# A change to a kernel

A Trainium2 kernel in raw Bass. Each change is traced through the code before it is run; then its result is given, and at the end why.

## The inputs

The reference program's inputs, by name, type and shape:

~~~text
x: float32 [3125, 128]
src: int32 [100000]
dst: int32 [100000]
edge_attr_32: float32 [100000, 32]
edge_type_8: int32 [100000]
edge_weight: float32 [100000]
L0_gnn_weight: float32 [128, 128]
L0_gnn_bias: float32 [128]
L0_gnn_bn_gamma: float32 [128]
L0_gnn_bn_beta: float32 [128]
L1_gnn_weight: float32 [8, 128, 128]
L2_gnn_att: float32 [8, 32]
L3_gnn_Wq: float32 [128, 128]
L3_gnn_bq: float32 [128]
L3_gnn_Wk: float32 [128, 128]
L3_gnn_bk: float32 [128]
L3_gnn_Wv: float32 [128, 128]
L3_gnn_bv: float32 [128]
L3_gnn_We: float32 [32, 8]
L3_gnn_be: float32 [8]
L3_gnn_Wo: float32 [128, 128]
L3_gnn_bo: float32 [128]
~~~

## The kernel

This version passes the check below. Parts that the changes do not touch are left out, as marked.

~~~python
import concourse.bass as bass
from concourse import mybir
from contextlib import ExitStack
F32 = mybir.dt.float32
BF16 = mybir.dt.bfloat16
I32 = mybir.dt.int32
ALU = mybir.AluOpType
ACT = mybir.ActivationFunctionType
AXX = mybir.AxisListType.X
ENG = mybir.EngineType
P = 128
N = 3125
F = 128
E = 100000
EF = 32
NREL = 8
HEADS = 8
HD = F // HEADS
NB = -(-N // P)
NBX = NB + 1
NLAST = N - (NB - 1) * P
NLAST16 = 48
EP = 125
EP16 = 112
EC = E // EP
REC = 16
# ... lines 27 to 29 left out
BODY = 16
QUAD = 4
HALF = 8
T = -(-(E // P + 1 + NB) // BODY) * BODY
BODIES = T // BODY
FL = P + 1
CE = BODIES * FL
# ... lines 37 to 41 left out
ATT_ROUNDS = EC // ATT // ATT_STEPS
GROUPS = P * EC // P
# ... lines 44 to 50 stand in the diff
NQ_FULL = T_FULL // QUAD
NH_FULL = T_FULL // HALF
RING = 6
# ... lines 54 to 60 stand in the diff
AHEAD = 3
ROUNDS = T // SPAN
CHUNKS = SPAN // BODY
# ... lines 64 to 69 stand in the diff
SET_AT = 4
# ... lines 71 to 78 stand in the diff
    with ctx:
        def sb(name, shape, dt=F32):
            return ctx.enter_context(nc.sbuf_tensor(name, shape, dt))
        def sem(name):
            return ctx.enter_context(nc.semaphore(name))
        def dram(name, shape, dt=F32):
            return nc.dram_tensor(name, shape, dt, kind="Internal").ap()
        rec = dram("rec", [P * EC, REC])
# ... lines 87 to 92 stand in the diff
        work = sb("work", [P, T * REC])
        scores = sb("scores", [P, T * HEADS])
        flags = sb("flags", [P, CE + 1], BF16)
        X = sb("X", [P, NB, F])
        nodes = sb("nodes", [P, NBX, F])
        acc = sb("acc", [P, NBX, F + HEADS])
        arena = sb("arena", [P, AHEAD * HALF * P + 5 * T])
        dst_local = sb("dst_local", [P, T + BODY])
        block_lo = sb("block_lo", [P, T])
        maps = sb("maps", [P, T], I32)
        idx_a = sb("idx_a", [P, T + BODY], I32)
# ... lines 104 to 106 left out
        node_no_i = sb("node_no_i", [P, 1], I32)
        node_no = sb("node_no", [P, 1])
        ones = sb("ones", [P, P])
        lower = sb("lower", [P, P])
        iota = sb("iota", [P, P])
# ... lines 112 to 128 left out
        cum = sb("cum", [P, 2, 28])
# ... lines 130 to 148 stand in the diff
        bn = sb("bn", [P, 4, F])
# ... lines 150 to 152 left out
        banks = ctx.enter_context(nc.psum_tensor("banks", [P, 8, QUAD * P], F32))
        psA = banks[:, 0:4, :].rearrange("p b (a c) -> p (b a) c", c=256)
# ... lines 155 to 157 left out
        N_OH = AHEAD * HALF * P
        onehot = arena[:, 0:N_OH].rearrange("p (a b c) -> p a b c", a=AHEAD, c=P)
        fields = arena[:, N_OH:N_OH + 5 * T].rearrange("p (a t) -> p a t", a=5)
        onehot_t = onehot[:, 2, :, :].rearrange("p (a b) c -> p a b c", b=QUAD)
        flat_acc_0 = acc[:, :, :].rearrange("p b f -> p (b f)")
        recs = work[:, 0:EC * REC].rearrange("p (c w) -> p c w", w=REC)
        H = work[:, 0:NB * F].rearrange("p (b f) -> p b f", f=F)
# ... lines 165 to 174 stand in the diff
        oht0 = SPAN * MSG + AHEAD * HALF
# ... lines 176 to 181 stand in the diff
        row_ring = work[:, 0:SPAN * F].rearrange("p (s w) -> p s w", w=F)
        gat_ring = work[:, 0:SPAN * (F + HEADS)].rearrange("p (s w) -> p s w", w=F + HEADS)
# ... lines 184 to 234 left out
        base_ps = psA[:, 2:4, :].rearrange("p a (b c) -> p (a b) c", c=P)
        ident = ident_w[:, HEADS:HEADS + P]
# ... lines 237 to 249 left out
        def rep(ap, n):
            return ap.rearrange("p (o k) -> p o k", o=1).to_broadcast([ap.shape[0], n, ap.shape[1]])
        def blocks_of(engine, row, first, n, top=NB):
            _, regs = nc.values_load_multi_w_load_instructions(
                maps[row:row + 1, bass.ds(first, n)], engines=[engine], min_val=0, max_val=top,
                skip_runtime_bounds_check_because="the tile map points to blocks 0 to NB")
            return regs
# ... lines 257 to 266 left out
        iota_set = sem("iota_set")
# ... lines 268 to 274 left out
        base_mm = sem("base_mm")
# ... lines 276 to 285 left out
        map_col = sem("map_col")
# ... lines 287 to 289 left out
        gap_out = sem("gap_out")
        tail_out = sem("tail_out")
# ... lines 292 to 295 left out
        quad_out = [sem(f"quad_out{i}") for i in range(QUADS)]
        quad_in = [sem(f"quad_in{i}") for i in range(QUADS)]
        msg_in = [sem(f"msg_in{i}") for i in range(RING)]
        oh_rdy = sem("oh_rdy")
        tr_done = sem("tr_done")
        oht_rdy = sem("oht_rdy")
# ... lines 302 to 307 stand in the diff
        added = sem("added")
# ... lines 309 to 345 left out
        tab_out = [sem(f"tab_out{i}") for i in range(TABS)]
        msgs_done = sem("msgs_done")
        bn_in = sem("bn_in")
        bn_mm = sem("bn_mm")
        bn_var = sem("bn_var")
# ... lines 351 to 370 stand in the diff
            def round_(g):
# ... lines 372 to 395 left out
        def field_out(copy, engine, i):
            engine.wait_ge(group_t, i + 1)
            k = min(P, T - (i // 4) * P)
            ts = slice((i // 4) * P, (i // 4) * P + k)
            ps = psT[:, i % 2, :, 0:k]
            if i % 4 == 0:
                ins = copy(fields[:, 0:4, ts], ps)
            elif i % 4 == 1:
                ins = copy(fields[:, 4, ts], ps[:, 0, :])
            else:
# ... lines 406 to 411 stand in the diff
            return psA[:, 4 * (b % 2):4 * (b % 2) + 4, :].rearrange("p a b -> p (a b)")
        @block.sync
        def _(sp):
            def edge_rows(dst, name, done):
                for rows in (slice(0, EP16), slice(EP16, EP)):
                    sp.dma_start(dst[rows, :], a[name].rearrange("(p c) -> p c", c=EC)[rows, :]).then_inc(done, 16)
            sp.wait_ge(pads_set, 1)
            edge_rows(dst_i, "dst", edges_in)
            edge_rows(src_i, "src", edges_in)
            sp.wait_ge(pads_set, 3)
# ... lines 422 to 435 left out
            sp.wait_ge(recs_set, 1)
            sp.dma_start(rec.rearrange("(p c) w -> p (c w)", c=EC), work[:, 0:EC * REC]).then_inc(rec_out, 16)
            sp.wait_ge(rec_out, 16)
            sp.wait_ge(flag_set, 1)
            unsorted = sp.value_load(flag[0:1, 0:1], min_val=0, max_val=1)
            with sp.If(unsorted):
                sp.wait_ge(so_pass, 1)
                sp.dma_start(work[:, 0:EC * REC], rec2.rearrange("(p c) w -> p (c w)", c=EC)).then_inc(so_in, 16)
# ... lines 444 to 458 stand in the diff
                sp.wait_ge(h_out_act, b + 1)
                sp.dma_start(rel_table.rearrange("(n r) f -> n (r f)", r=NREL)[b * P:(b + 1) * P, :],
                             rel_stage[:, b % TABS, :]).then_inc(tab_out[b % TABS], 16)
            wait_rows(sp, 2, early[-1])
            wait_rows(sp, 2, late.start)
            sp.dma_start(gat_table.rearrange("(b p) w -> p b w", p=P)[:, :, 0:F], H).then_inc(tab_out[0], 16)
            sp.wait_ge(h_out, 3 * NB)
            sp.dma_start(gat_table.rearrange("(b p) w -> p b w", p=P)[:, :, F:F + HEADS],
                         H2[:, :, 0:HEADS]).then_inc(tab_out[1], 16)
# ... lines 468 to 483 left out
        def _(pool):
# ... lines 485 to 491 left out
            nc.gpsimd.affine_select(out=ident_w[:], in_=ident_w[:], compare_op=ALU.not_equal, fill=1.0,
                                    base=HEADS, pattern=[[-1, P + 2 * HEADS]], channel_multiplier=1)\
# ... lines 494 to 499 left out
            nc.gpsimd.affine_select(out=head_mask[:], in_=head_mask[:], compare_op=ALU.is_ge, fill=0.0,
                                    base=HD - 1, pattern=[[HD, HEADS]], channel_multiplier=-1)\
                .then_inc(iota_set, 1)
            nc.gpsimd.memset(bn[:, :, :], 0.0).then_inc(row_zero, 1)
            pool.wait_ge(work_free, 1)
            pool.wait_ge(h_t, NB)
# ... lines 506 to 512 stand in the diff
                    bounds_check=PLACES - 1, oob_is_err=False).then_inc(gap_out, 16)
            pool.wait_ge(flag_set, 1)
            unsorted = pool.value_load(flag[0:1, 0:1], min_val=0, max_val=1)
            with pool.If(unsorted):
                pool.wait_ge(rec_out, 16)
                for n, target in enumerate((rec2, rec)):
                    pool.wait_ge(so_place, n + 1)
                    c0, s0 = n * 2 * (EC // HALF), n * 16 * HALF * (EC // HALF)
                    with pool.Fori(0, EC // HALF) as g:
                        nc.gpsimd.tensor_copy(sort_rec, recs[:, bass.ds(g * HALF, HALF), :]).then_inc(so_copy, 1)
# ... lines 523 to 525 left out
                        pool.sem_inc(pool_turns, 1)
                        for j in range(HALF):
                            nc.gpsimd.indirect_dma_start(
                                target, bass.IndirectOffsetOnAxis(ap=idx_ring[:, j:j + 1], axis=0),
                                sort_rec[:, j, :], None, bounds_check=P * EC - 1, oob_is_err=False)\
                                .then_inc(so_sent, 16)
# ... lines 532 to 538 stand in the diff
                k = min(P, T - c * P)
                nc.gpsimd.indirect_dma_start(
# ... lines 541 to 552 stand in the diff
                        msg_ring[:, t % SPAN, :], None).then_inc(quad_out[q % QUADS], 16)
# ... lines 554 to 559 stand in the diff
            for q in range(NQ_FULL):
                if q >= QUADS:
                    pool.wait_ge(agg, at_agg["1"] + QUAD * (q + 1) - SPAN)
                for t in range(QUAD * q, QUAD * (q + 1)):
                    nc.gpsimd.indirect_dma_start(
                        row_ring[:, t % SPAN, :], None, rel_table,
                        bass.IndirectOffsetOnAxis(ap=idx_b[:, t:t + 1], axis=0)).then_inc(quad_in[q % QUADS], 16)
# ... lines 567 to 582 left out
        def _(act):
# ... lines 584 to 698 left out
            for q in range(NQ_FULL):
                act.wait_ge(tr_done, q + 1)
# ... lines 701 to 706 stand in the diff
            std(2)
# ... lines 708 to 710 left out
            for b in range(NB):
                norm(1, b + 2)
                if b + 1 < NB:
# ... lines 714 to 720 stand in the diff
                if q >= REL_BUFS:
                    act.wait_ge(agg, at_agg["1"] + QUAD * (q - REL_BUFS + 1))
# ... lines 723 to 726 left out
            def together(q):
                act.wait_ge(apart_rdy, q + 1)
                nc.scalar.activation(rel_oh[:, q % REL_BUFS, :, :], rel_oh[:, q % REL_BUFS, :, :], ACT.Relu,
                                     bias=ones[:, 0:1], scale=-1.0).then_inc(oh_rdy, 1)
# ... lines 731 to 734 left out
            for q in range(NQ_FULL):
# ... lines 736 to 738 left out
                at = q - SET_AT - QUAD
# ... lines 740 to 762 left out
        def _(pe):
# ... lines 764 to 809 left out
                def turn(q):
                    pe.wait_ge(oh_rdy, at_oh[ph] + q + 1)
                    for j in range(QUAD):
                        ins = nc.tensor.transpose(psT[:, q % 2, j, :], span_oh[:, q % QUADS, j, :], ident)
                    ins.then_inc(tr_done, 1)
# ... lines 815 to 907 left out
                ins.then_inc(attr_mm, 1)
# ... lines 909 to 927 stand in the diff
            pe.wait_ge(flag_set, 1)
            unsorted = pe.value_load(flag[0:1, 0:1], min_val=0, max_val=1)
            with pe.If(unsorted):
                for n in range(2):
                    pe.wait_ge(so_tot, n + 1)
                    nc.tensor.matmul(psG[:, 1, 0, 0:NKEY], lower[:], tot[:], start=True, stop=False)
                    nc.tensor.matmul(psG[:, 1, 0, 0:NKEY], ones[:], totc[:], start=False, stop=True)\
# ... lines 935 to 949 stand in the diff
                ins.then_inc(map_mm, 1)
# ... lines 951 to 961 left out
            def turn(q):
                pe.wait_ge(oh_rdy, q + 1)
                if q >= DEEP:
                    pe.wait_ge(oht_rdy, q - DEEP + 1)
# ... lines 966 to 990 stand in the diff
                    ins = nc.tensor.matmul(block_sums[:, bass.ds(blocks[HALF * (h % 2) + j], 1), :],
                                           onehot[:, h % AHEAD, j, :], msg_seq[:, h % RING, j, 0:F],
                                           start=False, stop=False)
                ins.then_inc(agg, HALF)
# ... lines 995 to 1023 left out
            for q in range(NQ_FULL):
                if q % QUAD == 0:
                    blocks = blocks_of(ENG.PE, 0, QUAD * q, BODY)
                    if 0 <= q - SET_AT < 4 * SETS:
                        turn_ids((q - SET_AT) // 4)
                    if 0 <= q - END_AT < 20:
                        spread_ends((q - END_AT) // 4)
                pe.wait_ge(oh_rdy, at_oh["1"] + q + 1)
                pe.wait_ge(quad_in[q % QUADS], 16 * QUAD * (q // QUADS + 1))
                for j in range(QUAD):
                    ins = nc.tensor.matmul(block_sums[:, bass.ds(blocks[QUAD * (q % QUAD) + j], 1), :],
                                           rel_oh[:, q % REL_BUFS, j, :], row_ring[:, (QUAD * q + j) % SPAN, :],
                                           start=False, stop=False)
                ins.then_inc(agg, QUAD)
# ... lines 1038 to 1044 left out
        def _(dve):
            V = nc.vector
            def drain():
                dve.drain()
# ... lines 1049 to 1073 left out
            def soft_pass(n, f0, weights, score):
                ph, d0 = f"{n}", (F if f0 == 0 else 0)
# ... lines 1076 to 1119 left out
                def rescales(ch):
                    dve.wait_ge(rescale_exp, ch + (at_chunk[ph] + 1))
                    at = first_local[:, ch:ch + 1]
# ... lines 1123 to 1135 left out
                def add_quad(q, base):
                    dve.wait_ge(agg, q * QUAD + (at_agg[ph] + QUAD))
                    dve.wait_ge(added, q * QUAD + at_added[ph])
                    at = acc[:, bass.ds(base, QUAD), :]
# ... lines 1140 to 1152 left out
                def body(i, k, q, linking):
                    if k:
                        weigh(i, k, q)
                    if 0 <= q - 9 < NQ_FULL:
                        if k == 1:
                            held["bases"] = blocks_of(ENG.DVE, 96, (i - 2) * (QUAD + 1), QUAD, NBX - QUAD)
                            if i > 2:
                                dve.wait_ge(scaled, at_scaled[ph] + 2 * (i - 2))
# ... lines 1161 to 1163 left out
                    if k == 0:
                        weigh(i, k, q)
                    if q < NQ_FULL:
                        dve.wait_ge(got, at_got[ph] + q + 1)
                        dve.wait_ge(quad_in[q % QUADS], 16 * QUAD * (at_in[ph] * quad_turns[q % QUADS] + q // QUADS + 1))
                        score(q, sc_ring[:, i % CHUNKS, QUAD * HEADS * k:QUAD * HEADS * (k + 1)])
                    if linking:
                        pieces[k](i - 1)
                V.memset(carry[:, :], -BIG)
                drain()
                steps(body)
                dve.wait_ge(added, at_added[ph] + T_FULL)
# ... lines 1176 to 1212 left out
            drain()
# ... lines 1214 to 1219 stand in the diff
            wait_rows(dve, 0, early[-1])
# ... lines 1221 to 1231 left out
            for b in range(NBX + 1):
                V.tensor_scalar(unused[b % 2], key, thr[:, b:b + 1], 0.0, ALU.is_lt, ALU.add,
                                accum_out=cum[:, 0, b:b + 1])
                V.tensor_scalar(unused[2 + b % 2], cnt, thr[:, b:b + 1], 0.0, ALU.is_lt, ALU.add,
                                accum_out=cum[:, 1, b:b + 1])
# ... lines 1237 to 1243 stand in the diff
            dve.wait_ge(work_zero, 1)
# ... lines 1245 to 1247 left out
            V.tensor_copy(recs[:, :, T_], typ_i)
# ... lines 1249 to 1262 stand in the diff
            V.tensor_copy(rounded_f[:], rounded[:])
# ... lines 1264 to 1289 stand in the diff
            drain()
            V.tensor_scalar(gap_i[:, 1, :], gap_i[:, 0, :], P - 1, None, ALU.bitwise_and)
            V.tensor_scalar(gap_i[:, 2, :], gap_i[:, 0, :], 7, None, ALU.arith_shift_right)
# ... lines 1293 to 1299 stand in the diff
            V.tensor_scalar(gap_i[:, 0, :], gap[:, 0, :], float(PLACES), None, ALU.add).then_inc(gap_set, 1)
# ... lines 1301 to 1353 left out
            dve.wait_ge(consts_in, 16 * N_CONSTS)
# ... lines 1355 to 1361 stand in the diff
                V.tensor_tensor(map_tmp[0:NBX, :], map_tmp[0:NBX, :], map_tmp2[0:NBX, :], ALU.mult)
                drain()
                V.tensor_scalar(map_rhs[0:NBX, :], map_tmp[0:NBX, :], node_no[0:NBX, :], None, ALU.mult)\
                    .then_inc(map_col, 1)
                dve.wait_ge(map_mm, 2 + m)
                if m == 0:
# ... lines 1368 to 1372 left out
                    for c in range(TC):
# ... lines 1374 to 1379 stand in the diff
                    V.tensor_copy(maps[32 * m:32 * m + 32, cs], ps[32 * m:32 * m + 32, :])
# ... lines 1381 to 1386 left out
                for c in range(2):
                    ps = psA[64:96, 2 * c:2 * c + 2, :].rearrange("p a b -> p (a b)")[:, 0:T // 2]
# ... lines 1389 to 1404 left out
            V.tensor_copy(place_t, fields[:, 4, :])
# ... lines 1406 to 1412 stand in the diff
            V.scalar_tensor_tensor(idx_b[:, 0:T], map_rhs, float(NREL), fields[:, 2, :], ALU.mult, ALU.add)
# ... lines 1414 to 1417 left out
            drain()
# ... lines 1419 to 1425 stand in the diff
            drain()
# ... lines 1427 to 1457 stand in the diff
            dve.wait_ge(oh_rdy, at_oh["0b"])
# ... lines 1459 to 1467 stand in the diff
            V.tensor_scalar(bn[:, 0, :], psG[:, 0, 0, :], 1.0 / N, None, ALU.mult)
# ... lines 1469 to 1474 left out
            V.tensor_scalar(bn[:, 1, :], psG[:, 0, 0, :], 1.0 / N, LN_EPS, ALU.mult, ALU.add).then_inc(bn_var, 1)
# ... lines 1476 to 1485 left out
            drain()
# ... lines 1487 to 1493 stand in the diff
            def widen(m):
                k = min(QUAD, BODIES - QUAD * m)
                V.tensor_copy(scan_in[m % 2][:, 0:k, :].rearrange("p a (t h) -> p (a t) h", h=HEADS),
                              bc(dst_id[:, QUAD * BODY * m:BODY * (QUAD * m + k)], HEADS)).then_inc(ids_wide, 1)
# ... lines 1498 to 1531 left out
            for i in range(5):
                to = ids_row[i // 2][:, (i % 2) * (T // 2):(i % 2 + 1) * (T // 2)] if i < 4 else first_local
# ... lines 1534 to 1598 left out
~~~

## The check

Each version is built for the chip and then run in the instruction-level simulator with its race detector on. The run must end, and the outputs must be finite and agree with the reference within bounds. A version can fail by a data race, a semaphore race, a deadlock, NaN or inf, wrong values, a read of memory that it has not written, or a refusal by the build. The simulator fills memory that was never written with NaN and refuses most reads of bytes that still belong to an earlier tile.

## Change 1, to the kernel above

~~~diff
--- before.py
+++ after.py
@@ -44,7 +44,6 @@
 MG_T = E // P
 TC = -(-T // P)
 MSG = F + 1
-PLACES = P * T
 NQ = T // QUAD
 NH = T // HALF
 T_FULL = -(-(E // P + 1 + NB - 1) // HALF) * HALF
@@ -54,7 +53,7 @@
 SPAN = RING * HALF
 QUADS = SPAN // QUAD
 DEEP = 4
-HOTS = 8
+HOTS = 6
 TURNED = 5
 TURN_AHEAD = 3
 ENDS = 6
@@ -64,6 +63,16 @@
 SETS = -(-BODIES // QUAD)
 N_BASES = BODIES * (QUAD + 1)
 REL_BUFS = 7
+P_CUT = 100
+HALVES_A = -(-(P_CUT * EC // P + NB - 1) // HALF)
+HALVES_B = -(-((E - P_CUT * EC) // P + NB) // HALF)
+TM_A, TM_B = HALVES_A * HALF, HALVES_B * HALF
+TM = TM_A + TM_B
+NQ_A = -(-(P_CUT * EC // P + NB) // QUAD)
+NQ_B = NQ_FULL - NQ_A
+STAGES = 2
+B_COL = 256
+ORDER = [q for a in range(NQ_A) for q in ([a] if a % 4 < 3 or a // 4 >= NQ_B else [a, NQ_A + a // 4])]
 TAIL = NQ_FULL - 8
 TABS = 9
 KV_PARTS = (7, 7, 6, 4, 1)
@@ -71,8 +80,10 @@
 END_AT = SET_AT + 4 * SETS + 4
 N_FIRST = 1 + QUAD
 N_CONSTS = 5 + 7 + 1 + 2 * HEADS
+PLACES = P * TM
+assert P_CUT * EC % P == 0 and HALVES_A % 2 == 0 and sorted(ORDER) == list(range(NQ_FULL)) and B_COL >= BODIES * 5
 assert EP * EC == E and EC % (2 * ATT * ATT_BUFS) == 0 and NB % 2 == 1 and T * REC * 4 <= 56 * 1024
-assert SPAN * 2 * F + QUAD * F + 2 * QUAD * HEADS <= T * REC and SPAN * (F + 1) + AHEAD * HALF + (TURNED + HOTS) * QUAD * F <= T * REC and ROUNDS * SPAN == T and RING % 2 == RING % AHEAD == 0
+assert SPAN * 2 * F + QUAD * F + 2 * QUAD * HEADS <= T * REC and SPAN * (F + 1) + AHEAD * HALF + (TURNED + HOTS) * QUAD * F + STAGES * QUAD * (F + 1) <= T * REC and ROUNDS * SPAN == T and RING % 2 == RING % AHEAD == 0
 assert BODY * HEADS == P and CHUNKS == 3
 def gnn(nc, a, out):
     ctx = ExitStack()
@@ -87,6 +98,7 @@
         rec2 = dram("rec2", [P * EC, REC])
         msgs_all = dram("msgs", [2 * PLACES, MSG])
         msgs = msgs_all[0:PLACES, :]
+        late_msgs = dram("late_msgs", [NQ_B, P, QUAD * MSG])
         rel_table = dram("rel_table", [NB * P * NREL, F])
         gat_table = dram("gat_table", [NB * P, F + HEADS])
         kv_table = dram("kv_table", [NB * P, 2 * F])
@@ -130,19 +142,21 @@
         tot = sb("tot", [P, NKEY])
         totc = sb("totc", [P, NKEY])
         base = sb("base", [P, NKEY])
-        below = sb("below", [NBX, 4])
-        rounded = sb("rounded", [NBX, 3], I32)
-        rounded_f = sb("rounded_f", [NBX, 3])
-        n_tiles = sb("n_tiles", [NBX, 2])
-        first_tile = sb("first_tile", [NBX, 2])
-        end_tile = sb("end_tile", [NBX, 2])
+        below = sb("below", [NBX, 6])
+        rounded = sb("rounded", [NBX, 4], I32)
+        rounded_f = sb("rounded_f", [NBX, 4])
+        n_tiles = sb("n_tiles", [NBX, 3])
+        first_tile = sb("first_tile", [NBX, 3])
+        end_tile = sb("end_tile", [NBX, 3])
         shift = sb("shift", [NBX, 1])
-        bounds = sb("bounds", [NBX, 3])
-        diag = sb("diag", [NBX, 3, NBX])
+        bounds = sb("bounds", [NBX, 6])
+        some = sb("some", [NBX, 1])
+        phase = sb("phase", [P, 2])
+        diag = sb("diag", [NBX, 6, NBX])
         group_f = sb("group_f", [P, TC])
         group_i = sb("group_i", [P, TC], I32)
-        gap = sb("gap", [P, 4, NB])
-        gap_i = sb("gap_i", [P, 3, NB], I32)
+        gap = sb("gap", [P, 4, 2 * NB])
+        gap_i = sb("gap_i", [P, 3, 2 * NB], I32)
         nxt = sb("nxt", [P, 2], I32)
         flag = sb("flag", [P, 1], I32)
         vio = sb("vio", [P, 4])
@@ -165,10 +179,12 @@
         H2 = work[:, NB * F:2 * NB * F].rearrange("p (b f) -> p b f", f=F)
         sc_t = scores[:, :].rearrange("p (t h) -> p t h", h=HEADS)
         msg_ring = work[:, 0:SPAN * MSG].rearrange("p (s w) -> p s w", w=MSG)
-        msg_seq = work[:, 0:SPAN * MSG].rearrange("p (i s f) -> p i s f", i=RING, f=MSG)
+        seq0 = SPAN * MSG + AHEAD * HALF
+        msg_seq = work[:, seq0:seq0 + SPAN * MSG].rearrange("p (i s f) -> p i s f", i=RING, f=MSG)
         group_rows = [work[:, c * P * REC:(c + 1) * P * REC] for c in range(TC - 1)] + [
             attr[:, :, :, :].rearrange("p a b c -> p (a b c)")[:, 0:P * REC]]
         src_lo = flags[:, 0:2 * T].bitcast(F32)
+        src_lo_b = flags[:, 2 * T:2 * T + 2 * TM_B].bitcast(F32)
         src_f = fields[:, 1, :]
         weight = fields[:, 3, :]
         src_local = work[:, SPAN * MSG:SPAN * MSG + AHEAD * HALF]
@@ -176,6 +192,8 @@
         onehot_tq = work[:, oht0:oht0 + TURNED * QUAD * P].rearrange("p (r q c) -> p r q c", q=QUAD, c=P)
         ohq0 = oht0 + TURNED * QUAD * P
         onehot_q = work[:, ohq0:ohq0 + HOTS * QUAD * P].rearrange("p (r q c) -> p r q c", q=QUAD, c=P)
+        stage0 = ohq0 + HOTS * QUAD * P
+        stage = work[:, stage0:stage0 + STAGES * QUAD * MSG].rearrange("p (r s w) -> p r s w", r=STAGES, w=MSG)
         quad_bank = [psA[:, 2 * i:2 * i + 2, :].rearrange("p a (b c) -> p (a b) c", c=P) for i in range(4)]
         ps_turn = [psT[:, 0, :, :], psT[:, 1, :, :], quad_bank[0], quad_bank[1]]
         ps_got = [psG[:, 0, :, :], psG[:, 1, :, :], quad_bank[2], quad_bank[3]]
@@ -302,6 +320,9 @@
         got = sem("got")
         pool_turns = sem("pool_turns")
         quad_rdy = sem("quad_rdy")
+        stage_rdy = sem("stage_rdy")
+        stage_out = [sem(f"stage_out{i}") for i in range(STAGES)]
+        reload_ok = sem("reload_ok")
         prod_rdy = sem("prod_rdy")
         sum_rdy = sem("sum_rdy")
         agg = sem("agg")
@@ -351,20 +372,21 @@
         bn_sd = sem("bn_sd")
         out_done = sem("out_done")
         block = ctx.enter_context(nc.Block())
-        at_agg = {"0b": 0, "1": T_FULL, "2": 2 * T_FULL, "3": 3 * T_FULL}
+        at_agg = {"0b": 0, "1": TM, "2": TM + T_FULL, "3": TM + 2 * T_FULL}
         at_added = {"2": 2 * HALF, "3": T_FULL + 4 * HALF}
-        at_quad = {"0a": 0, "2": NQ_FULL, "3": 2 * NQ_FULL}
-        at_got = at_quad
-        at_oh = {"0a": 0, "0b": NQ_FULL, "1": NQ_FULL + NH_FULL, "2": 2 * NQ_FULL + NH_FULL,
-                 "3": 3 * NQ_FULL + NH_FULL}
-        at_turn = at_quad
-        at_oht = at_quad
+        at_quad = {"2": NQ_A, "3": NQ_A + NQ_FULL}
+        at_got = {"2": NQ_FULL, "3": 2 * NQ_FULL}
+        at_oh = {"0a": 0, "0b": NQ_FULL, "1": NQ_FULL + TM // HALF, "2": 2 * NQ_FULL + TM // HALF,
+                 "3": 3 * NQ_FULL + TM // HALF}
+        at_turn = at_got
+        at_oht = at_got
         quad_turns = [len(range(k, NQ_FULL, QUADS)) for k in range(QUADS)]
         at_in = {"1": 0, "2": 1, "3": 2}
         at_chunk = {"2": 0, "3": BODIES}
         at_scaled = {"2": 0, "3": 2 * (BODIES - 1)}
         squares_at = {"bn": 0}
-        tab_1 = [len(range(i, NB, TABS)) for i in range(TABS)]
+        tab_late = [len(range(i, NQ_B, TABS)) for i in range(TABS)]
+        tab_1 = [len(range(i, NB, TABS)) + tab_late[i] for i in range(TABS)]
         tab_2 = [k + (i < 2) for i, k in enumerate(tab_1)]
         tab_at = {1: tab_1, 2: tab_2, 3: [k + (i < len(KV_PARTS)) for i, k in enumerate(tab_2)]}
         def attr_rounds(engine, start, stop, first, second, steps=range(ATT_STEPS)):
@@ -406,6 +428,13 @@
                 h = 4 * (i % 4 - 2)
                 ins = copy(sc_t[:, ts, h:h + 4].rearrange("p t h -> p h t"), ps)
             ins.then_inc(field_copy[i % 2], 1)
+        def late_wait(engine, q):
+            engine.wait_ge(tab_out[(q - NQ_A) % TABS], 16 * ((q - NQ_A) // TABS + 1))
+        def quad_made(engine, q):
+            if q < NQ_A:
+                engine.wait_ge(quad_rdy, q + 1)
+            else:
+                engine.wait_ge(stage_rdy, q - NQ_A + 1)
         def sum_set(q):
             return QUAD * ((q - TAIL) % 3) if q > TAIL else 0
         def pout(b):
@@ -444,15 +473,25 @@
                 sp.wait_ge(so_pass, 2)
             with sp.Else():
                 sp.nop()
-            msgs_p = msgs.rearrange("(p t) w -> p (t w)", t=T)
+            msgs_p = msgs.rearrange("(p t) w -> p (t w)", t=TM)
             def load_half(first, h):
                 sp.dma_start(msg_seq[:, h, :, :].rearrange("p s w -> p (s w)"),
                              msgs_p[:, bass.ds(first * MSG, HALF * MSG)]).then_inc(msg_in[h], 16)
-            sp.wait_ge(msgs_done, 1)
-            for h in range(RING):
-                load_half(h * HALF, h)
-            for h in range(RING, NH_FULL):
-                sp.wait_ge(agg, at_agg["0b"] + (h - RING + 1) * HALF)
+            for j in range(NQ_B):
+                sp.wait_ge(stage_rdy, j + 1)
+                sp.dma_start(late_msgs[j], stage[:, j % STAGES, :, :].rearrange("p s w -> p (s w)"))\
+                    .then_inc(stage_out[j % STAGES], 16)
+            for i in range(STAGES):
+                sp.wait_ge(stage_out[i], 16 * len(range(i, NQ_B, STAGES)))
+            sp.wait_ge(quad_rdy, NQ_A)
+            sp.wait_ge(reload_ok, 1)
+            for k in range(QUADS):
+                sp.wait_ge(quad_out[k], 16 * QUAD * len(range(k, NQ_A, QUADS)))
+            for h in range(TM // HALF):
+                if h >= RING:
+                    sp.wait_ge(agg, at_agg["0b"] + (h - RING + 1) * HALF)
+                if h == HALVES_A:
+                    sp.wait_ge(msgs_done, 1)
                 load_half(h * HALF, h % RING)
             for b in range(NB):
                 sp.wait_ge(h_out, NB + b + 1)
@@ -506,7 +545,7 @@
             nc.gpsimd.memset(recs[:, :, POS_ + 1:REC], 0.0).then_inc(work_zero, 1)
             pool.wait_ge(row_zero, 1)
             pool.wait_ge(gap_set, 1)
-            for b in range(NB):
+            for b in range(2 * NB):
                 nc.gpsimd.indirect_dma_start(
                     msgs, bass.IndirectOffsetOnAxis(ap=gap_i[:, 0, b:b + 1], axis=0),
                     bn[:, :, :].rearrange("p a f -> p (a f)")[:, 0:MSG], None,
@@ -532,7 +571,7 @@
                         pool.wait_ge(so_sent, g * (16 * HALF) + (s0 + 16 * HALF))
                     pool.sem_inc(so_pass, 1)
             with pool.Else():
-                pool.nop()
+                pool.sem_inc(reload_ok, 1)
             pool.wait_ge(rec_out, 16)
             pool.wait_ge(map_set, 1)
             for c in range(TC):
@@ -541,12 +580,16 @@
                     group_rows[c][0:k, :], None, rec.rearrange("(g e) w -> g (e w)", e=P),
                     bass.IndirectOffsetOnAxis(ap=group_i[0:k, c:c + 1], axis=0),
                     bounds_check=GROUPS - 1, oob_is_err=False).then_inc(group_in[c], 16)
-            pool.wait_ge(gap_out, 16 * NB)
-            pool.dma_start(msgs.rearrange("(p t) w -> p t w", t=T)[:, MG_T:T, :],
-                           rep(bn[:, :, :].rearrange("p a f -> p (a f)")[:, 0:MSG], T - MG_T)).then_inc(tail_out, 16)
-            pool.wait_ge(tail_out, 16)
+            pool.wait_ge(gap_out, 16 * 2 * NB)
+            for first, top in ((P_CUT * EC // P, TM_A), (TM_A + (E - P_CUT * EC) // P, TM)):
+                pool.dma_start(msgs.rearrange("(p t) w -> p t w", t=TM)[:, first:top, :],
+                               rep(bn[:, :, :].rearrange("p a f -> p (a f)")[:, 0:MSG], top - first)).then_inc(tail_out, 16)
+            pool.wait_ge(tail_out, 32)
             for q in range(NQ_FULL):
-                pool.wait_ge(quad_rdy, q + 1)
+                if q < NQ_A:
+                    pool.wait_ge(quad_rdy, q + 1)
+                else:
+                    late_wait(pool, q)
                 for t in range(QUAD * q, QUAD * (q + 1)):
                     nc.gpsimd.indirect_dma_start(
                         msgs_all, bass.IndirectOffsetOnAxis(ap=idx_a[:, t:t + 1], axis=0),
@@ -554,6 +597,7 @@
             for k in range(QUADS):
                 pool.wait_ge(quad_out[k], 16 * QUAD * quad_turns[k])
             pool.sem_inc(msgs_done, 1)
+            pool.sem_inc(reload_ok, 1)
             pool.wait_ge(bn_in, 1)
             for i in range(TABS):
                 pool.wait_ge(tab_out[i], 16 * tab_at[1][i])
@@ -701,6 +745,14 @@
                 if q >= TURNED:
                     act.wait_ge(got, q - TURNED + 1)
                 nc.scalar.activation(onehot_tq[:, q % TURNED, :, :], ps_turn[q % DEEP], ACT.Copy).then_inc(oht_rdy, 1)
+            for q in range(NQ_A, NQ_FULL):
+                j, k = q - NQ_A, QUAD * (q % QUADS)
+                act.wait_ge(stage_out[j % STAGES], 16 * (j // STAGES + 1))
+                if j >= TABS:
+                    act.wait_ge(tab_out[j % TABS], 16 * (j // TABS))
+                act.wait_ge(quad_out[q % QUADS], 16 * QUAD * (q // QUADS))
+                act.dma_start(msg_ring[:, k:k + QUAD, :].rearrange("p s w -> p (s w)"), late_msgs[j])\
+                    .then_inc(tab_out[j % TABS], 16)
             squares(squares_at["bn"])
             act.wait_ge(bn_var, 1)
             nc.scalar.activation(bn[:, 2, :], bn[:, 1, :], ACT.Sqrt).then_inc(bn_sd, 1)
@@ -714,7 +766,7 @@
                     transpose_out(1, b + 1)
                 act.wait_ge(h_mm, NB + b + 1)
                 if b >= TABS:
-                    act.wait_ge(tab_out[b % TABS], 16 * (b // TABS))
+                    act.wait_ge(tab_out[b % TABS], 16 * (b // TABS + tab_late[b % TABS]))
                 nc.scalar.activation(rel_stage[:, b % TABS, 0:512], pout(b)[:, 0:512], ACT.Copy)\
                     .then_inc(h_out_act, 1)
             def apart(q):
@@ -909,19 +961,19 @@
             attr_rounds(pe, 0, 1, attr_transposes, bias_products)
             attr_rounds(pe, 1, 2, attr_transposes, bias_products, range(ATT_STEPS // 2))
             pe.wait_ge(counts_set, 1)
-            for m in range(2):
-                for i in range(2):
-                    nc.tensor.matmul(base_ps[0:NBX, 2, 2 * m + i:2 * m + i + 1], cum[:, m, i:i + NBX],
-                                     ones[:, 0:1], start=True, stop=True)
+            for i in range(2):
+                nc.tensor.matmul(base_ps[0:NBX, 2, i:i + 1], cum[:, 0, i:i + NBX], ones[:, 0:1], start=True, stop=True)
+                nc.tensor.matmul(base_ps[0:NBX, 2, 2 + 2 * i:4 + 2 * i], cum[:, 1, i:i + NBX], phase[:], start=True, stop=True)
             nc.tensor.matmul(base_ps[:, 1, 0:2], ones[:], vio[:, 2:4], start=True, stop=True).then_inc(base_mm, 1)
             pe.wait_ge(map_col, 1)
-            nc.tensor.matmul(base_ps[0:NBX, 2, 0:2], lower[0:NBX, 0:NBX], n_tiles[:], start=True, stop=True)\
+            nc.tensor.matmul(base_ps[0:NBX, 2, 0:3], lower[0:NBX, 0:NBX], n_tiles[:], start=True, stop=True)\
                 .then_inc(map_mm, 1)
             pe.wait_ge(map_col, 2)
-            nc.tensor.matmul(base_ps[:, 0, 0:NB], lower[:], tot[:, 0:NB], start=True, stop=False)
-            nc.tensor.matmul(base_ps[:, 0, 0:NB], ones[0:NBX, :], diag[:, 0, 0:NB], start=False, stop=True)
-            nc.tensor.matmul(base_ps[:, 1, 0:2 * NBX], ones[0:NBX, :],
-                             diag[:, 1:3, :].rearrange("p a b -> p (a b)"), start=True, stop=True).then_inc(base_mm, 1)
+            nc.tensor.matmul(base_ps[:, 0, 0:2 * NB], lower[:], tot[:, 0:2 * NB], start=True, stop=False)
+            nc.tensor.matmul(base_ps[:, 0, 0:2 * NB].rearrange("p (a b) -> p a b", b=NB), ones[0:NBX, :],
+                             diag[:, 0:2, 0:NB], start=False, stop=True)
+            nc.tensor.matmul(base_ps[:, 1, 0:4 * NBX], ones[0:NBX, :],
+                             diag[:, 2:6, :].rearrange("p a b -> p (a b)"), start=True, stop=True).then_inc(base_mm, 1)
             attr_rounds(pe, 1, 2, attr_transposes, bias_products, range(ATT_STEPS // 2, ATT_STEPS))
             attr_rounds(pe, 2, ATT_ROUNDS, attr_transposes, bias_products)
             bias_products(ATT_ROUNDS - 1, ATT_STEPS - 1)
@@ -935,15 +987,16 @@
                         .then_inc(so_base, 1)
             with pe.Else():
                 pe.nop()
-            for m in range(2):
+            for m in range(3):
                 pe.wait_ge(map_col, 3 + m)
                 if m == 0:
                     for c in range(TC):
                         k = min(P, T - c * P)
                         nc.tensor.matmul(psG[0:k, 1, 3, c:c + 1], map_tmp[0:NBX, c * P:c * P + k], shift[:],
                                          start=True, stop=True)
-                for c in range(2):
-                    ins = nc.tensor.matmul(psA[:, 4 * m + 2 * c:4 * m + 2 * c + 2, :]
+                for c in range(2 if m < 2 else 1):
+                    at = 4 * (m % 2) + 2 * c
+                    ins = nc.tensor.matmul(psA[:, at:at + 2, :]
                                            .rearrange("p a b -> p (a b)")[:, 0:T // 2],
                                            ones[0:NBX, :], map_rhs[0:NBX, c * (T // 2):(c + 1) * (T // 2)],
                                            start=True, stop=True)
@@ -966,25 +1019,31 @@
                 for j in range(QUAD):
                     ins = nc.tensor.transpose(ps_turn[q % DEEP][:, j, :], onehot_q[:, q % HOTS, j, :], ident)
                 ins.then_inc(tr_done, 1)
-            for q in range(TURN_AHEAD):
-                turn(q)
-            for q in range(NQ_FULL):
-                if q % QUAD == 0:
-                    regs = blocks_of(ENG.PE, 0, q * QUAD, BODY)
-                if q + TURN_AHEAD < NQ_FULL:
-                    turn(q + TURN_AHEAD)
-                pe.wait_ge(oht_rdy, q + 1)
-                if q >= DEEP:
-                    pe.wait_ge(quad_rdy, q - DEEP + 1)
+            for i in range(TURN_AHEAD):
+                turn(i)
+            for i, q in enumerate(ORDER):
+                if q >= NQ_A:
+                    blocks = blocks_of(ENG.PE, 0, QUAD * q, QUAD)
+                else:
+                    if q % QUAD == 0:
+                        regs = blocks_of(ENG.PE, 0, q * QUAD, BODY)
+                    blocks = regs[QUAD * (q % QUAD):QUAD * (q % QUAD) + QUAD]
+                if i + TURN_AHEAD < NQ_FULL:
+                    turn(i + TURN_AHEAD)
+                pe.wait_ge(oht_rdy, i + 1)
+                if i >= DEEP:
+                    quad_made(pe, ORDER[i - DEEP])
                 for j in range(QUAD):
-                    ins = nc.tensor.matmul(ps_got[q % DEEP][:, j, :], onehot_tq[:, q % TURNED, j, :],
-                                           nodes[:, bass.ds(regs[QUAD * (q % QUAD) + j], 1), :], start=True, stop=True)
+                    ins = nc.tensor.matmul(ps_got[i % DEEP][:, j, :], onehot_tq[:, i % TURNED, j, :],
+                                           nodes[:, bass.ds(blocks[j], 1), :], start=True, stop=True)
                 ins.then_inc(got, 1)
-            pe.wait_ge(quad_rdy, NQ_FULL)
+            pe.wait_ge(stage_rdy, NQ_B)
+            pe.wait_ge(quad_rdy, NQ_A)
             zero_blocks(True)
-            for h in range(NH_FULL):
+            for h in range(TM // HALF):
                 if h % 2 == 0:
-                    blocks = blocks_of(ENG.PE, 32, HALF * h, BODY)
+                    blocks = blocks_of(ENG.PE, 32, HALF * h, BODY) if h < HALVES_A else \
+                        blocks_of(ENG.PE, 96, B_COL + HALF * (h - HALVES_A), BODY)
                 pe.wait_ge(oh_rdy, at_oh["0b"] + h + 1)
                 pe.wait_ge(msg_in[h % RING], 16 * (h // RING + 1))
                 for j in range(HALF):
@@ -1214,6 +1273,8 @@
             V.tensor_copy(tile_no, map_rhs)
             V.tensor_scalar(thr[:], iota[:, 0:NKEY], float(P), None, ALU.mult)
             V.tensor_copy(node_no[:], node_no_i[:]).then_inc(dve_consts, 1)
+            V.tensor_scalar(phase[:, 0:1], node_no_i[:], P_CUT, None, ALU.is_lt)
+            V.tensor_scalar(phase[:, 1:2], node_no_i[:], P_CUT, None, ALU.is_ge)
             dve.wait_ge(x_in, 48)
             layernorm(1)
             drain()
@@ -1237,7 +1298,10 @@
                 if b % 2 == 1:
                     drain()
             drain()
-            V.tensor_tensor(tot[:, 0:NB], cum[:, 1, 1:NB + 1], cum[:, 1, 0:NB], ALU.subtract)
+            V.tensor_tensor(totc[:, 0:NB], cum[:, 1, 1:NB + 1], cum[:, 1, 0:NB], ALU.subtract)
+            drain()
+            for i in range(2):
+                V.tensor_scalar(tot[:, i * NB:(i + 1) * NB], totc[:, 0:NB], phase[:, i:i + 1], None, ALU.mult)
             V.tensor_scalar(key_i, src_i, 7, None, ALU.arith_shift_right)
             drain()
             V.tensor_copy(key, key_i).then_inc(counts_set, 1)
@@ -1249,14 +1313,14 @@
             V.tensor_copy(recs[:, :, W_], w_in)
             dve.wait_ge(base_mm, 1)
             V.tensor_scalar(flag[:, 0:1], base_ps[:, 1, 0:1], 0.5, None, ALU.is_gt)
-            V.tensor_copy(below[:], base_ps[0:NBX, 2, 0:4])
+            V.tensor_copy(below[:], base_ps[0:NBX, 2, 0:6])
             drain()
             V.tensor_scalar(rounded[:, 0:1], below[:, 1:2], float(P - 1), None, ALU.add)
             V.tensor_copy(rounded[:, 1:2], below[:, 0:1])
-            V.tensor_tensor(bounds[:, 1:2], below[:, 3:4], below[:, 2:3], ALU.subtract)
-            V.tensor_tensor(bounds[:, 2:3], below[:, 1:2], below[:, 0:1], ALU.is_gt)
-            drain()
-            V.tensor_scalar(rounded[:, 2:3], bounds[:, 1:2], float(P - 1), None, ALU.add)
+            V.tensor_tensor(bounds[:, 2:4], below[:, 4:6], below[:, 2:4], ALU.subtract)
+            V.tensor_tensor(some[:], below[:, 1:2], below[:, 0:1], ALU.is_gt)
+            drain()
+            V.tensor_scalar(rounded[:, 2:4], bounds[:, 2:4], float(P - 1), None, ALU.add)
             drain()
             V.tensor_scalar(rounded[:], rounded[:], 7, None, ALU.arith_shift_right)
             drain()
@@ -1264,26 +1328,31 @@
             drain()
             V.tensor_tensor(n_tiles[:, 0:1], rounded_f[:, 0:1], rounded_f[:, 1:2], ALU.subtract)
             drain()
-            V.scalar_tensor_tensor(n_tiles[:, 0:1], n_tiles[:, 0:1], bounds[:, 2:3], ones[0:NBX, 0:1], ALU.mult, ALU.max)
-            V.tensor_scalar(n_tiles[:, 1:2], rounded_f[:, 2:3], 1.0, None, ALU.max).then_inc(map_col, 1)
+            V.scalar_tensor_tensor(n_tiles[:, 0:1], n_tiles[:, 0:1], some[:], ones[0:NBX, 0:1], ALU.mult, ALU.max)
+            V.tensor_scalar(n_tiles[:, 1:3], rounded_f[:, 2:4], 1.0, None, ALU.max).then_inc(map_col, 1)
             dve.wait_ge(map_mm, 1)
-            V.tensor_copy(first_tile[:], base_ps[0:NBX, 2, 0:2])
+            V.tensor_copy(first_tile[:], base_ps[0:NBX, 2, 0:3])
             drain()
             V.tensor_tensor(end_tile[:], first_tile[:], n_tiles[:], ALU.add)
             V.tensor_tensor(shift[:], rounded_f[:, 1:2], first_tile[:, 0:1], ALU.subtract)
-            V.tensor_scalar(bounds[:, 0:1], first_tile[:, 1:2], float(P), None, ALU.mult)
-            drain()
-            V.tensor_tensor(bounds[:, 1:2], bounds[:, 1:2], bounds[:, 0:1], ALU.add)
-            V.tensor_scalar(bounds[:, 2:3], end_tile[:, 1:2], float(P), None, ALU.mult)
-            drain()
-            for i in range(3):
+            for i, top in enumerate((0, TM_A)):
+                V.tensor_scalar(bounds[:, i:i + 1], first_tile[:, 1 + i:2 + i], float(top), float(P), ALU.add, ALU.mult)
+            drain()
+            V.tensor_tensor(bounds[:, 2:4], bounds[:, 2:4], bounds[:, 0:2], ALU.add)
+            for i, top in enumerate((0, TM_A)):
+                V.tensor_scalar(bounds[:, 4 + i:5 + i], end_tile[:, 1 + i:2 + i], float(top), float(P), ALU.add, ALU.mult)
+            drain()
+            for i in range(6):
                 V.tensor_scalar(diag[:, i, :], ident[0:NBX, 0:NBX], bounds[:, i:i + 1], None, ALU.mult)
-            V.scalar_tensor_tensor(end_tile[:], ident[0:NBX, NB:NB + 1].to_broadcast([NBX, 2]), 1e6, end_tile[:],
+            V.scalar_tensor_tensor(end_tile[:], ident[0:NBX, NB:NB + 1].to_broadcast([NBX, 3]), 1e6, end_tile[:],
                                    ALU.mult, ALU.add).then_inc(map_col, 1)
             dve.wait_ge(base_mm, 2)
-            V.tensor_scalar(base[:, 0:NB], base_ps[:, 0, 0:NB], -1.0, None, ALU.add)
-            V.tensor_scalar(gap[:, 0, :], base_ps[:, 1, 0:NB], node_no[:], None, ALU.add)
-            V.tensor_copy(gap[:, 1, :], base_ps[:, 1, NBX:NBX + NB])
+            V.tensor_scalar(base[:, 0:NB], base_ps[:, 0, 0:NB], phase[:, 0:1], -1.0, ALU.mult, ALU.add)
+            drain()
+            V.scalar_tensor_tensor(base[:, 0:NB], base_ps[:, 0, NB:2 * NB], phase[:, 1:2], base[:, 0:NB], ALU.mult, ALU.add)
+            ends = base_ps[:, 1, 0:4 * NBX].rearrange("p (a b) -> p a b", b=NBX)[:, :, 0:NB]
+            V.tensor_scalar(gap[:, 0, :].rearrange("p (a b) -> p a b", b=NB), ends[:, 0:2, :], node_no[:], None, ALU.add)
+            V.tensor_copy(gap[:, 1, :].rearrange("p (a b) -> p a b", b=NB), ends[:, 2:4, :])
             drain()
             V.tensor_copy(gap_i[:, 0, :], gap[:, 0, :])
             V.tensor_tensor(gap[:, 1, :], gap[:, 0, :], gap[:, 1, :], ALU.is_lt)
@@ -1293,7 +1362,7 @@
             drain()
             V.tensor_copy(gap[:, 2:4, :], gap_i[:, 1:3, :])
             drain()
-            V.scalar_tensor_tensor(gap[:, 0, :], gap[:, 2, :], float(T), gap[:, 3, :], ALU.mult, ALU.add)
+            V.scalar_tensor_tensor(gap[:, 0, :], gap[:, 2, :], float(TM), gap[:, 3, :], ALU.mult, ALU.add)
             drain()
             V.scalar_tensor_tensor(gap[:, 0, :], gap[:, 0, :], -float(PLACES), gap[:, 1, :], ALU.add, ALU.mult)
             drain()
@@ -1355,7 +1424,7 @@
             V.tensor_scalar(att_blk[:, 0:HEADS], head_mask[:], att_col[:, 0:1], None, ALU.mult)
             V.tensor_scalar(att_blk[:, HEADS:2 * HEADS], head_mask[:], att_col[:, 1:2], None, ALU.mult)
             drain()
-            for m in range(2):
+            for m in range(3):
                 V.tensor_scalar(map_tmp[0:NBX, :], tile_no[0:NBX, :], first_tile[:, m:m + 1], None, ALU.is_ge)
                 V.tensor_scalar(map_tmp2[0:NBX, :], tile_no[0:NBX, :], end_tile[:, m:m + 1], None, ALU.is_lt)
                 drain()
@@ -1374,6 +1443,12 @@
                         k = min(P, T - c * P)
                         V.tensor_scalar(group_i[0:k, c:c + 1], group_f[0:k, c:c + 1], float(GROUPS - 1), None, ALU.min)
                     V.tensor_copy(vio[:, 1:2], zeros[:, 0:1]).then_inc(map_set, 1)
+                if m == 2:
+                    ps = psA[:, 0:2, :].rearrange("p a b -> p (a b)")
+                    V.tensor_copy(maps[96:P, B_COL:B_COL + TM_B + HALF], ps[96:P, 0:TM_B + HALF])
+                    V.tensor_scalar(src_lo_b, ps[:, 0:TM_B], float(P), None, ALU.mult)
+                    drain()
+                    continue
                 for c in range(2):
                     ps = psA[:, 4 * m + 2 * c:4 * m + 2 * c + 2, :].rearrange("p a b -> p (a b)")[:, 0:T // 2]
                     cs = slice(c * (T // 2), (c + 1) * (T // 2))
@@ -1406,7 +1481,6 @@
             V.tensor_scalar(map_rhs, src_f, float(NB * P - 1), None, ALU.min)
             V.tensor_scalar(dst_id, fields[:, 0, :], 1.0, None, ALU.add)
             drain()
-            V.tensor_copy(block_lo[:], src_lo)
             V.tensor_scalar(place_t2, place_t, P - 1, None, ALU.bitwise_and)
             V.tensor_scalar(map_tmp, dst_local[:, 0:T], float(P), None, ALU.is_lt)
             V.tensor_scalar(map_tmp2, dst_local[:, 0:T], 0.0, None, ALU.is_ge)
@@ -1419,7 +1493,7 @@
             V.tensor_copy(fields[:, 4, :], place_t)
             V.tensor_tensor(dst_id, dst_id, map_tmp, ALU.mult)
             drain()
-            V.scalar_tensor_tensor(fields[:, 0, :], fields[:, 0, :], float(T), fields[:, 4, :], ALU.mult, ALU.add)
+            V.scalar_tensor_tensor(fields[:, 0, :], fields[:, 0, :], float(TM), fields[:, 4, :], ALU.mult, ALU.add)
             V.tensor_scalar(dst_id, dst_id, -1.0, None, ALU.add)
             drain()
             V.tensor_tensor(fields[:, 0, :], fields[:, 0, :], tile_no, ALU.subtract)
@@ -1427,31 +1501,38 @@
             V.tensor_tensor(fields[:, 0, :], fields[:, 0, :], map_tmp, ALU.mult)
             drain()
             V.tensor_tensor(idx_a[:, 0:T], fields[:, 0, :], tile_no, ALU.add).then_inc(tiles_set, 1)
-            def hot_deep(q):
-                if q >= HOTS:
-                    dve.wait_ge(tr_done, q - HOTS + 1)
-                V.tensor_tensor(onehot_q[:, q % HOTS, :, :], rep(iota[:, :], QUAD),
+            def hot_deep(i):
+                q = ORDER[i]
+                if i >= HOTS:
+                    dve.wait_ge(tr_done, i - HOTS + 1)
+                V.tensor_tensor(onehot_q[:, i % HOTS, :, :], rep(iota[:, :], QUAD),
                                 bc(dst_local[:, QUAD * q:QUAD * q + QUAD], P), ALU.is_equal).then_inc(oh_rdy, 1)
-            for q in range(HOTS - 1):
-                hot_deep(q)
-            for q in range(NQ_FULL):
-                if q + HOTS - 1 < NQ_FULL:
-                    hot_deep(q + HOTS - 1)
-                k = QUAD * (q % QUADS)
-                dve.wait_ge(got, q + 1)
-                if q >= QUADS:
-                    dve.wait_ge(quad_out[q % QUADS], 16 * QUAD * (q // QUADS))
-                V.tensor_tensor(msg_ring[:, k:k + QUAD, 0:F], ps_got[q % DEEP],
+            for i in range(HOTS - 1):
+                hot_deep(i)
+            for i, q in enumerate(ORDER):
+                if i + HOTS - 1 < NQ_FULL:
+                    hot_deep(i + HOTS - 1)
+                dve.wait_ge(got, i + 1)
+                if q < NQ_A:
+                    to, made = msg_ring[:, QUAD * (q % QUADS):QUAD * (q % QUADS) + QUAD, :], quad_rdy
+                    if q >= QUADS:
+                        dve.wait_ge(quad_out[q % QUADS], 16 * QUAD * (q // QUADS))
+                else:
+                    j = q - NQ_A
+                    to, made = stage[:, j % STAGES, :, :], stage_rdy
+                    if j >= STAGES:
+                        dve.wait_ge(stage_out[j % STAGES], 16 * (j // STAGES))
+                V.tensor_tensor(to[:, :, 0:F], ps_got[i % DEEP],
                                 bc(weight[:, QUAD * q:QUAD * q + QUAD], F), ALU.mult)
-                V.tensor_copy(msg_ring[:, k:k + QUAD, F], src_f[:, QUAD * q:QUAD * q + QUAD]).then_inc(quad_rdy, 1)
-            dve.wait_ge(tr_done, at_turn["2"])
-            dve.wait_ge(msgs_done, 1)
-            V.tensor_scalar(idx_a[:, 0:T], src_f, float(NB * P - 1), None, ALU.min)
+                V.tensor_copy(to[:, :, F], src_f[:, QUAD * q:QUAD * q + QUAD]).then_inc(made, 1)
+            dve.wait_ge(tr_done, NQ_FULL)
             def prepare(h):
                 b = h % AHEAD
                 local = src_local[:, b * HALF:(b + 1) * HALF]
                 dve.wait_ge(msg_in[h % RING], 16 * (h // RING + 1))
-                V.tensor_tensor(local, msg_seq[:, h % RING, :, F], block_lo[:, HALF * h:HALF * h + HALF], ALU.subtract)\
+                low = src_lo[:, HALF * h:HALF * h + HALF] if h < HALVES_A else \
+                    src_lo_b[:, HALF * (h - HALVES_A):HALF * (h - HALVES_A) + HALF]
+                V.tensor_tensor(local, msg_seq[:, h % RING, :, F], low, ALU.subtract)\
                     .then_inc(src_sub, 1)
                 dve.wait_ge(src_sub, h + 1)
                 V.tensor_tensor(onehot[:, b, :, :], rep(iota[:, :], HALF), bc(local, P), ALU.is_equal).then_inc(oh_rdy, 1)
@@ -1459,9 +1540,11 @@
             prepare(0)
             prepare(1)
             prepare(2)
-            for h in range(AHEAD, NH_FULL):
+            for h in range(AHEAD, TM // HALF):
                 dve.wait_ge(agg, at_agg["0b"] + HALF * (h - AHEAD + 1))
                 prepare(h)
+            dve.wait_ge(msgs_done, 1)
+            V.tensor_scalar(idx_a[:, 0:T], src_f, float(NB * P - 1), None, ALU.min)
             dve.wait_ge(sums_done, 1)
             V.tensor_tensor(H, block_sums[:, 0:NB, :], rep(vecs[:, 0, :], NB), ALU.add).then_inc(bn_in, 1)
             dve.wait_ge(bn_mm, 1)
@@ -1487,7 +1570,7 @@
             layernorm(2)
             def rel_out(b, ps):
                 if b >= TABS:
-                    dve.wait_ge(tab_out[b % TABS], 16 * (b // TABS))
+                    dve.wait_ge(tab_out[b % TABS], 16 * (b // TABS + tab_late[b % TABS]))
                 return V.tensor_copy(rel_stage[:, b % TABS, 512:1024], ps[:, 512:1024])
             for b in range(NB):
                 block_out(1, b, rel_out)
~~~

### Trace

1. Hunks in order.
- Constants: HOTS becomes 6; the source order is split at partition 100 (TM_A, TM_B, TM); ORDER, STAGES, B_COL and PLACES = P*TM are set.
- DRAM gains late_msgs. Small SBUF tensors widen, and some and phase are new.
- work views: msg_seq moves to seq0, stage is new, src_lo_b lies in flags.
- Semaphores: stage_rdy, stage_out, reload_ok. The at_* and tab_* tables change.
- SP: stage copies, then reloads that start before msgs_done.
- Pool: 2*NB gap writes, two tail fills, late waits, reload_ok increments.
- ACT: late reload into msg_ring, shifted tab_out waits.
- PE: count matmuls, third map, ORDER loop, 105 halves.
- DVE: phase counts, bases, gaps, third map, ORDER loop, prepare without block_lo.

2. Numbers. NB=25, T=816, T_FULL=808, NQ_FULL=202, QUADS=12. HALVES_A = ceil(649/8) = 82, TM_A=656. HALVES_B = ceil(181/8) = 23, TM_B=184. TM=840, 105 halves. NQ_A = ceil(650/4) = 163, NQ_B=39. ORDER inserts 163+a//4 after a=3,7,...,155; a=159 has 159//4=39 and inserts nothing. That is 202 distinct quads, and the assertion holds. BODIES=51, so B_COL=256 covers 255.

3. Do the split regions hold the edges? A has 80000 edges, at most floor((80000+25*127)/128)=649 tiles, within 656. B has 20000, at most 181, within 184. At least 625 and 157 tiles are used, so fills from 625 and from 656+156=812 leave no unwritten place, since gap writes finish each block's last tile.

4. Space in work. msg_ring is 0:6192, src_local 6192:6216, onehot_tq 6216:8776, onehot_q 8776:11848, stage 11848:12880, within 13056. msg_seq is 6216:12408, so it overlays onehot_tq, onehot_q and part of stage. Can SP load too early? It waits for stage_rdy 39, both stage_out totals (20*16 and 19*16) and `sp.wait_ge(quad_rdy, NQ_A)`. ORDER ends with 162, whose product follows `got` 202, and so every transpose and gather. The overlay is free then. Scatters read msg_ring, which is now disjoint.

5. The stage ring. j=0,1 go straight in; j=2 waits stage_out[0]>=16; j=38 waits >=304, nineteen copies. SP issues a copy after stage_rdy j+1, in DVE's order. ACT waits `16 * (j // STAGES + 1)` before reading late_msgs[j]; the next copy on that semaphore is another DRAM slice.

6. Late reload into msg_ring. q=163 takes slot 7 and waits quad_out[7]>=64*13; quads 7..151 are 13 turns. q=174 takes slot 6 and waits 64*14; 6..162 are 14 turns. q=201 takes slot 9 and waits 64*16, which needs late quads 165, 177 and 189 scattered; Pool reaches them in order after late_wait. No cycle. Could late increments satisfy SP's wait for A early? They require the full earlier count of the same slot first, so no.

7. tab_out. j=9 waits 16 on index 0; j=38 is index 2 and waits 64. late counts are 5,5,5,4,... for 39 over 9. The rel_stage waits add tab_late, and tab_at builds on the same totals. Pool's msgs_done follows every late wait, so table increments cannot mix with late ones.

8. reload_ok. In the sorted case the Else increments it and SP may go on once A's quads have landed. Group 624 sits at tile at most 624+24=648, below 652, so the first 163 quads hold every A edge. Later scatters target tiles 656 and up, or the spare rows. SP reads columns t<656 until `if h == HALVES_A` and msgs_done. Row addresses p*840+t are disjoint. In the unsorted case only the last increment exists, so everything is out first. Both increments are Pool's, in order.

9. Matmuls for counts. base_ps is one bank in four 128-column parts. Columns 0,1 hold key counts, 2:4 and 4:6 the two phases; `below[4:6]-below[2:4]` gives counts. 2*NB=50 and 4*NBX=104 columns fit. The two-matmul group on part 0 ends before part 1 starts with start=True, which clears bits and not data (the Trainium skill's PSUM page). Shapes [26,2,25] and [P,2,25] match. tot needs NKEY>=50; NKEY's line is left out.

10. Bases and gaps. diag 0,1 are starts (first+0, first+656)*128; 2,3 data ends; 4,5 tile ends. `ends[:, 0:2]` and `ends[:, 2:4]` select those. The two base instructions are separated by drain, and each takes one PSUM input, so the one-PSUM-input limit for VectorE holds. Rows use float(TM) in gap and in scatter alike.

11. Third map. PE waits map_col 5, writes bank 0, columns 0:408; DVE waits map_mm 4. DVE copies 192 columns to maps[96:128, 256:448]; PE's last load is at 256+8*22=432, 16 wide, ending at 448. Tiles past the end map to block 25 through the 1e6 addition. m=0's reads of bank 0 precede map_col 5. The `psA[64:96]` read has lines left out before and after it; whether the trip m=1 reaches it cannot be read.

12. The removed block_lo copy. prepare reads src_lo in flags[0:1632] and src_lo_b in flags[1632:2000], of 6580. Does flags get overwritten before half 104? The printed lines show no writer of it before phase 1, where turn_ids and spread_ends run. Hidden aliases stay unseen.

13. The ORDER loop. i=0..4 hot directly; trip i makes hot i+5 after tr_done i; PE turned i+2 by trip i-1. ps_got[i%4] is reused after quad_made(ORDER[i-4]), in DVE's own order. At trip 4, q=163, PE loads four registers; regs are reloaded at q=4. The A products wait quad_out as before. No cycle between PE, DVE, SP and Pool appears.

14. Phase 0b. h=6 waits agg>=8, h=104 waits 99*8=792. agg ends at 840 = at_agg["1"]. oh_rdy ends at 202+105, equal to at_oh["1"]. quad_rdy carries 163, equal to at_quad["2"]; got carries 202. H overwrites the msg_ring region only after msgs_done and sums_done, and idx_a is rewritten after msgs_done, before bn_in releases Pool.

15. Weighing. No printed line yields a fault. The riskiest new access is SP's load of A rows into msg_seq while late scatters still run; it is closed by the quad_out waits over range(k, NQ_A, QUADS) together with the stage and quad_rdy waits, and msgs_done at half 82. Remaining doubt lies in flags' longer life and in the psA[64:96] read, both behind omitted lines. The forecast is that the version passes.

Verdict before the run: it passes the check (chance of passing: 71 in 100).

### Result

The version passed the check. It also gave the right result on a Trainium2 chip.

## Why change 1 passed

A near version failed with a data race:

~~~text
RaceCondition: Single-core race (core 0)
WRITE(arena) without proper synchronization with prior op READ(arena) which is DVE instruction #1213, but this WRITE is only synchronized with DVE instructions through #1210.
Prior Instruction I-86158 : DVE TensorScalarPtr out=[dt.int32@idx_a_set:[[832, 128], [1, 816]]] in=[dt.float32@arena_set+3888:[[7152, 128], [1, 816]], 3199] op0=AluOpType.min reverse0=False op1=AluOpType.bypass reverse1=False apply_transpose=False is_tensor_scalar_addr=False is_scalar_tensor_tensor=False is_tensor_tensor_scan=False negate_second_output=False 
[cut]
~~~

From that version to this one (the hunks that bear on the fault; 7 others are left out):

~~~diff
--- before.py
+++ after.py
@@ -1542,4 +1544,6 @@
                 dve.wait_ge(agg, at_agg["0b"] + HALF * (h - AHEAD + 1))
                 prepare(h)
+            dve.wait_ge(msgs_done, 1)
+            V.tensor_scalar(idx_a[:, 0:T], src_f, float(NB * P - 1), None, ALU.min)
             dve.wait_ge(sums_done, 1)
             V.tensor_tensor(H, block_sums[:, 0:NB, :], rep(vecs[:, 0, :], NB), ALU.add).then_inc(bn_in, 1)
@@ -1567,9 +1571,8 @@
             def rel_out(b, ps):
                 if b >= TABS:
-                    dve.wait_ge(tab_out[b % TABS], 16 * (b // TABS))
+                    dve.wait_ge(tab_out[b % TABS], 16 * (b // TABS + tab_late[b % TABS]))
                 return V.tensor_copy(rel_stage[:, b % TABS, 512:1024], ps[:, 512:1024])
             for b in range(NB):
                 block_out(1, b, rel_out)
-            V.tensor_scalar(idx_a[:, 0:T], src_f, float(NB * P - 1), None, ALU.min)
             def widen(m):
                 k = min(QUAD, BODIES - QUAD * m)
~~~

The easily broken place is `V.tensor_scalar(idx_a[:, 0:T], src_f, float(NB * P - 1), None, ALU.min)`. It can run neither too early nor too late.

Too early, it overwrites offsets that the late scatters still use; `dve.wait_ge(msgs_done, 1)` closes that side.

Too late, another writer has taken `src_f`'s bytes. `src_f` is `fields[:, 1, :]`, which starts at arena element 3072 + 816 = 3888, the address in the message. The near version had the copy after the `block_out(1, b, rel_out)` loop. The READ(arena) is DVE #1213, while the later WRITE(arena) is synchronized with DVE only through #1210. The passing version puts the copy before `dve.wait_ge(sums_done, 1)` and the `bn_in` increment, so it precedes the whole second layer-norm and block output on DVE. A wait on later DVE work of that kind then covers it.

The message cuts off the writer. It may be a phase 1 write on another engine through a view defined in left-out lines; the printed text does not show which. The rule is the message's, for this pair: this write must be synchronized with the prior read of those bytes. The change moves this copy, so the near fault lies in its lines.

The trace in hindsight. The forecast was right, but the trace closed only half of the real risk. Step 14 decided most: it placed the `idx_a` rewrite after `msgs_done` and before `bn_in`, which covers the offsets. It never asked when `src_f`'s arena bytes are reused, the side on which the near version failed. Step 15 named the early `msg_seq` load as riskiest; its waits do close that access.

Steps 9, 11 and 12 rested partly on left-out lines. The result settles, for the simulator, NKEY's width, the `psA[64:96]` read and the longer life of `flags`.

To carry over. When a copy is moved later past a drain of scatters, check both ends: the last user of its destination, and the first later writer of its source's bytes under any view, with a wait that covers the copy's new position.
